# A change to a kernel

A Trainium2 kernel in raw Bass. Each change is traced through the code before it is run; then its result is given, and at the end why.

## The inputs

From the reference program:

~~~python
kernel_name = 'mk_prb_d1_jaxref_r4_eef77a'
_drawn_inputs = setup_inputs
def setup_inputs(seed: int=0):
    np.random.seed(seed)
    _w = jnp.asarray
    def _L0_attn_setup():
        import jax, jax.numpy as jnp
        import numpy as np
        B, T, D, H = (2, 512, 256, 16)
        DH = D // H
        ROPE_BASE = 10000.0
        def _rope(Xh, cos, sin):
            x0 = Xh[..., 0::2]
            x1 = Xh[..., 1::2]
            r0 = cos * x0 - sin * x1
            r1 = sin * x0 + cos * x1
            return jnp.stack((r0, r1), axis=-1).reshape(Xh.shape)
        key = jax.random.key(seed)
        ks = jax.random.split(key, 5)
        s = 1.0 / np.sqrt(D)
        return {'X': jax.random.normal(ks[0], (B, T, D), dtype=jnp.float32), 'W_q': jax.random.normal(ks[1], (D, D), dtype=jnp.float32) * s, 'W_k': jax.random.normal(ks[2], (D, D), dtype=jnp.float32) * s, 'W_v': jax.random.normal(ks[3], (D, D), dtype=jnp.float32) * s, 'W_o': jax.random.normal(ks[4], (D, D), dtype=jnp.float32) * s}
    _L0_attn_in = _L0_attn_setup()
    def _L0_ffn_setup():
        import jax, jax.numpy as jnp
        import numpy as np
        FP8_E4M3_MAX = 448.0
        def fake_quant_fp8(t):
            amax = jnp.max(jnp.abs(t))
            scale = FP8_E4M3_MAX / jnp.maximum(amax, 1e-12)
            q = (t * scale).astype(jnp.float8_e4m3fn).astype(jnp.float32)
            return q / scale
        key = jax.random.key(seed)
        k1, k2, k3 = jax.random.split(key, 3)
        d_in, d_out = (256, 256)
        x = jax.random.normal(k1, (4, 2048, d_in), dtype=jnp.float32)
        weight = jax.random.normal(k2, (d_out, d_in), dtype=jnp.float32) * (1.0 / np.sqrt(d_in))
        bias = jax.random.normal(k3, (d_out,), dtype=jnp.float32) * 0.01
        return {'x': x, 'weight': weight, 'bias': bias}
    _L0_ffn_in = _L0_ffn_setup()
    _d = {'L0_attn_X': _L0_attn_in['X'], 'L0_attn_W_q': _L0_attn_in['W_q'], 'L0_attn_W_k': _L0_attn_in['W_k'], 'L0_attn_W_v': _L0_attn_in['W_v'], 'L0_attn_W_o': _L0_attn_in['W_o'], 'L0_ffn_weight': _L0_ffn_in['weight'], 'L0_ffn_bias': _L0_ffn_in['bias']}
    _x0 = _d['L0_attn_X']
    _d['L0_attn_X'] = jax.random.normal(jax.random.fold_in(jax.random.key(seed), 1), (8, 512, 256), dtype=_x0.dtype)
    del _x0
    return _d
def setup_inputs(seed=0):
    import zlib
    import numpy as np
    out = dict(_drawn_inputs(seed))
    spreads = {}
    factors = {'L0_ffn_bias': 8.0}
    for name, (base, spread) in spreads.items():
        noise = np.random.default_rng([zlib.crc32(name.encode()), seed]).standard_normal(out[name].shape)
        drawn = base * np.exp(spread * noise) if base else spread * noise
        out[name] = jnp.asarray(drawn.astype(out[name].dtype))
    for name, factor in factors.items():
        out[name] = (out[name] * factor).astype(out[name].dtype)
    return out
~~~

## The kernel

This version passes the check below. Parts that the changes do not touch are left out, as marked.

~~~python
from contextlib import ExitStack
import numpy as np
import concourse.bass as bass
from concourse import mybir
F32 = mybir.dt.float32
BF16 = mybir.dt.bfloat16
F32R = mybir.dt.float32r
F16 = mybir.dt.float16
U32 = mybir.dt.uint32
ALU = mybir.AluOpType
ACT = mybir.ActivationFunctionType
AX = mybir.AxisListType
P = 128
NB, T, D = 8, 512, 256
H, DH = 16, 16
J = DH // 2
NQ = T // P
NC = D // P
HG = 4
NG = H // HG
SLOTS = 5 * NG
LEAD = 10
PAIR = 2 * T
SCALE = float(DH) ** -0.5
# ... lines 25 to 36 stand in the diff
ITEMS_UP_TO = [sum(len(MAX_BANKS[i % len(MAX_BANKS)]) for i in range(f + 1)) for f in range(BANKS)]
assert BANKS == 2 * SLOTS and ITEMS_UP_TO[-1] == ITEMS
OFFSETS = {("v", 0): 0, ("mt", 1): 1, ("v", 1): 2, ("o", 0): 23, ("o", 1): 24, ("o", 2): 25, ("o", 3): 26, ("mt", 2): 7,
           ("at", 0): 28, ("qk", 0): -32, ("at", 1): 29, ("qk", 1): -30, ("fin", 0): 31, ("at", 2): 32, ("mt", 3): 12,
# ... lines 41 to 55 stand in the diff
             for (kind, k), off in OFFSETS.items() for n in range(NB) if (kind, n) != ("qk", 0)]
    items += [(slot, len(order), kind, n, k) for slot, kind, n, k in SPREAD]
    return [(slot, kind, n, k) for slot, _, kind, n, k in sorted(items) if n < NB - 1 or kind not in ("o", "at", "fin")]
SHARED = schedule()
SHARED_BANK = {item[1:]: i % 2 for i, item in enumerate(SHARED)}
FIRST_SLOT, END_SLOT = -LEAD, SLOTS * NB + 3
HALVES = 2 * SLOTS
ST_BANK = [i % 2 for i in range(HALVES)]
ST_BEFORE = [i - 2 for i in range(HALVES)]
def shared_at(slot, *kinds):
    return [item[1:] for item in SHARED if item[0] == slot and item[1] in kinds]
def exponent_slot(slot):
    n, s = divmod(slot, SLOTS)
    return (n, s) if 0 <= n < NB else None
def maximum_slot(slot):
    return exponent_slot(slot + LEAD)
def batch_at(slot, offset, first=0):
    n, rest = divmod(slot - offset, SLOTS)
    return n if rest == 0 and first <= n < NB else None
def chain_at(slot, *step):
    if slot == EARLY_CHAIN[step]:
        return 1
    return batch_at(slot, CHAIN[step], 2)
def residual_at(slot, loop, last):
    for n in range(NB):
        if slot == SLOTS * n + (loop if n < NB - 1 else last):
            return n
    return None
# ... lines 84 to 90 stand in the diff
        eng.wait_ge(sem, count)
def unit_parts(u, half):
    if u < 2:
        return [(2 * u + half, 0, 0)]
    if u < 4:
        return [(2 * (u - 2) + half, 3, 0), (2 * (u - 2) + half, 1, P)]
    return [(2 * half + i, 2, 2 * P * i) for i in range(2)]
def attention_ffn_block(nc, x, wq, wk, wv, wo, wf, bias, cos, sin, out):
    with ExitStack() as ctx:
        def sb(name, shape, dt=F32):
            return ctx.enter_context(nc.sbuf_tensor(name, shape, dt))
        def pb(name, shape):
            return ctx.enter_context(nc.psum_tensor(name, shape, F32))
        def sem(name):
            return ctx.enter_context(nc.semaphore(name))
# ... lines 106 to 109 left out
        bias_sb = sb("bias_sb", [P, D])
        cos_sb = sb("cos_sb", [P, T])
        sin_sb = sb("sin_sb", [P, T])
        ident = sb("ident", [P, P])
# ... lines 114 to 128 stand in the diff
        rden = sb("rden", [P, H])
        attn = sb("attn", [P, NQ, D])
# ... lines 131 to 136 stand in the diff
        nmean = sb("nmean", [P, 2, NQ])
        half = sb("half", [P, NQ])
# ... lines 139 to 144 left out
        amax_b = sb("amax_b", [P, 2])
        inv = sb("inv", [P, 2])
# ... lines 147 to 156 stand in the diff
            if n < NB - 1 or qb < 2:
                return attnT[:, qb % 2]
            return rot[:, qb - 2, 0:D].rearrange("p (c n) -> p c n", c=NC)
# ... lines 160 to 164 left out
        st_ps = [pb(f"st_ps{i}", [P, T]) for i in range(2)]
        s_ps = [pb(f"s_ps{i}", [P, T]) for i in range(3)]
        o_ps = pb("o_ps", [P, T])
        m_ps = [pb(f"m_ps{i}", [P, T]) for i in range(2)]
        shared = {item: m_ps[bank] for item, bank in SHARED_BANK.items()}
# ... lines 170 to 176 stand in the diff
        x_in = [sem(f"x_in{n}") for n in range(NB)]
        res_in = sem("res_in")
        parts_out = [sem(f"parts_out{w}") for w in range(2)]
        early_out = [sem(f"early_out{w}") for w in range(2)]
        first_in = [sem(f"first_in{g}") for g in range(2)]
        stack_in = [sem(f"stack_in{i}") for i in range(2)]
        shift_in = [sem(f"shift_in{i}") for i in range(2)]
        y_out = sem("y_out")
        consts = sem("consts")
# ... lines 186 to 188 left out
        ln_rstd = sem("ln_rstd")
        xn_done = sem("xn_done")
        xn_turned = sem("xn_turned")
        xnT_copied = sem("xnT_copied")
# ... lines 193 to 196 left out
        w_high = sem("w_high")
        w_split = sem("w_split")
# ... lines 199 to 204 stand in the diff
        pv_done = sem("pv_done")
        exp_done = sem("exp_done")
        max_done = sem("max_done")
        roped = sem("roped")
        v_copied = sem("v_copied")
        heads_copied = sem("heads_copied")
        recip_done = sem("recip_done")
# ... lines 212 to 217 stand in the diff
        max_begun = sem("max_begun")
        mask_begun = sem("mask_begun")
# ... lines 220 to 227 stand in the diff
        qc_done = sem("qc_done")
        qw_done = sem("qw_done")
# ... lines 230 to 236 stand in the diff
            return [(0, 1), (1, 2)] if n == 0 else [(0, 2)]
        def rotate(eng, n, w):
            eng.wait_ge(roped, 4 * n + 2 * w + 2)
            if n > 0:
                eng.wait_ge(low_done[1 - w], 2 * (n + w))
            if (n, w) == (1, 0):
                eng.wait_ge(low_done[0], 2)
# ... lines 244 to 259 stand in the diff
        def _(eng):
            def load_x(n):
                eng.dma_start(x_of(n), x[n].rearrange("(n p) d -> p n d", p=P)).then_inc(x_in[n], 16)
            def write_parts(n, w):
                eng.wait_ge(low_done[w], 2 * n + 2)
# ... lines 265 to 294 stand in the diff
                    wait_past(eng, y_out, 16 * n)
                else:
                    eng.wait_ge(rotated[1], 2 * NB)
                eng.dma_start(residual_of(n)[:, :, :], x[n].rearrange("(n p) d -> p n d", p=P)).then_inc(res_in, 16)
# ... lines 299 to 315 left out
            for dst, src in ((wf_sb, wf), (wv_sb[:, :, :], wv), (wo_sb[:, :, :], wo)):
                eng.dma_start(dst, src.rearrange("(c p) n -> p c n", p=P)).then_inc(w_in, 16)
# ... lines 318 to 320 left out
            for g in range(2):
                for w in range(2):
                    read_stack(0, w, 0, slice(HG * g, HG * (g + 1)), first_in[g])
            for w in range(2):
                read_stack(0, w, 1)
            for slot in range(FIRST_SLOT, END_SLOT):
                n = residual_at(slot, 20, 14)
                if n is not None:
                    load_residual(n)
                for g, off in enumerate((-3, 2, 8, 13)):
                    n = batch_at(slot, off)
                    if n is not None:
                        shift_rows(n, g)
                for w in range(2):
                    n = chain_at(slot, "write", w)
                    if n is not None:
                        write_parts(n, w)
                for i, w in ((0, 0), (0, 1), (1, 0), (1, 1)):
# ... lines 339 to 345 stand in the diff
            eng.wait_ge(y_out, 16 * (NB - 1 + NQ))
        @block.gpsimd
        def _(eng):
            eng.memset(ident[:, :], 0.0).then_inc(consts, 1)
            eng.memset(half[:, :], -0.5).then_inc(consts, 1)
            eng.memset(causal[:, :], 0.0).then_inc(consts, 1)
# ... lines 352 to 355 left out
            eng.affine_select(out=causal[:, T - P:T], in_=causal[:, T - P:T], compare_op=ALU.is_ge, fill=NEG,
                              base=0, pattern=[[-1, P]], channel_multiplier=1).then_inc(consts, 1)
            def invert(n):
                p = n % 2
                eng.wait_ge(ln_ve, 2 * n + 2)
                wait_past(eng, xn_done, NQ * (n - 1))
                eng.tensor_tensor(rstd[:, p, :], ve[:, p, :], half[:, :], ALU.pow).then_inc(ln_rstd, 1)
# ... lines 363 to 370 stand in the diff
                eng.tensor_tensor(parts_of[:, 1], raw, parts_of[:, 0].bitcast(F32), ALU.subtract).then_inc(w_split, 1)
            def split_x(n):
                eng.wait_ge(x_high, n)
                wait_past(eng, full["qk"], 4 * n if n > 1 else 0)
# ... lines 375 to 392 left out
            eng.wait_ge(consts, 7)
            invert(0)
            eng.wait_ge(ln_rstd, 2)
            fill_ones(1)
            eng.wait_ge(consts, 8)
            invert(1)
# ... lines 399 to 416 stand in the diff
                if n is not None:
                    split_x(n)
# ... lines 419 to 431 stand in the diff
                    eng.tensor_tensor(wf_q[:, :, :].rearrange("p c n -> p (c n)"), qv[:, 0:nw], qe[:, 0:nw],
                                      ALU.subtract).then_inc(wquant, 1)
                for n in quant_at(slot, "qw"):
                    eng.wait_ge(qc_done, n + 1)
                    eng.tensor_tensor(qv[:, :], qv[:, :], qe[:, :], ALU.add).then_inc(qw_done, 1)
                for n in quant_at(slot, "xq"):
                    eng.wait_ge(qw_done, n + 1)
                    if n < NB - 1:
                        wait_past(eng, full["fin"], 4 * n)
                    else:
# ... lines 442 to 447 stand in the diff
                    eng.tensor_tensor(residual_of(n)[:, :, :], residual_of(n)[:, :, :],
                                      bias_sb[:, None, :].to_broadcast([P, NQ, D]), ALU.add)\
                       .then_inc(res_done, 1)
        @block.vector
        def _(eng):
            def statistics(*batches):
                for n in batches:
                    eng.wait_ge(x_in[n], 16)
                    for t in range(NQ):
                        eng.bn_stats(stats[:, n % 2, t, :], x_of(n)[:, t, :]).then_inc(ln_stat, 1)
                for n in batches:
                    eng.wait_ge(ln_stat, NQ * (n + 1))
                    eng.sem_inc(agg_begun)
                    for t in range(NQ):
                        eng.bn_aggr(mv_b[:, n % 2, t, :], stats[:, n % 2, t, :]).then_inc(ln_agg, 1)
                for n in batches:
                    p = n % 2
                    eng.wait_ge(ln_agg, NQ * (n + 1))
                    wait_past(eng, ln_rstd, 2 * (n - 1))
                    eng.tensor_scalar(ve[:, p, :], mv_b[:, p, :, 1], EPS, None, ALU.add).then_inc(ln_ve, 1)
                    eng.tensor_scalar(nmean[:, p, :], mv_b[:, p, :, 0], -1.0, None, ALU.mult).then_inc(ln_ve, 1)
            def largest(n):
                eng.wait_ge(xnT_copied, 2 * (n + 1))
                eng.tensor_reduce(amax[:, n:n + 1], x_of(n), AX.XY, ALU.max,
                                  apply_absolute_value=True).then_inc(amax_done, 1)
            def rope(n, k, bank):
                r, w = k % 2, k // 2
                eng.wait_ge(full["qk"], 4 * n + k + 1)
# ... lines 476 to 483 stand in the diff
                    eng.wait_ge(w_in, 16 * 4)
                    eng.tensor_reduce(amax[:, NB:NB + 1], wf_sb[:, :, :], AX.XY, ALU.max,
                                      apply_absolute_value=True).then_inc(amax_done, 1)
                    eng.wait_ge(amax_done, NB + 1)
                    eng.tensor_reduce(amax2[:, 0:1], amax[:, 0:NB], AX.X, ALU.max).then_inc(amax_done, 1)
# ... lines 489 to 496 left out
                if s == 19:
                    eng.wait_ge(full["spread"], 2)
# ... lines 499 to 501 left out
                    eng.reciprocal(inv[:, :], amax_b[:, :]).then_inc(wquant, 1)
                    eng.tensor_scalar(unscale[:, :], amax_b[:, :], 1.0 / FP8_MAX, None, ALU.mult).then_inc(wquant, 1)
# ... lines 504 to 510 stand in the diff
                    eng.wait_ge(qw_exp, 1)
                    eng.tensor_scalar(qe[:, 0:nw], qe[:, 0:nw], 2.0 ** -6, 1.5 * 2.0 ** 20, ALU.max, ALU.mult)\
                       .then_inc(wquant, 1)
            def row_max(n, f):
                pair, m = divmod(f, len(MAX_BANKS))
                at = BANKS * n + f
# ... lines 517 to 536 left out
            def finish(n, qb, bank):
# ... lines 538 to 540 left out
                eng.scalar_tensor_tensor(out=residual_of(n)[:, qb, :], in0=bank[:, 0:D], scalar=both[:, 0:1],
                                         in1=residual_of(n)[:, qb, :], op0=ALU.mult, op1=ALU.add)\
                   .then_inc(fin_done, 1)
            def split_max(n, g, bank):
                c = NG * n + g
                rows = ITEMS // NG
# ... lines 547 to 586 stand in the diff
                                      ALU.bitwise_and).then_inc(qe_done, 1)
                for n in quant_at(slot, "qc"):
                    eng.wait_ge(qe_done, n + 1)
                    eng.tensor_scalar(qe[:, :], qe[:, :], 2.0 ** -6, 1.5 * 2.0 ** 20, ALU.max, ALU.mult)\
# ... lines 591 to 596 left out
        def _(eng):
            def normalise(n):
                p = n % 2
                eng.wait_ge(ln_rstd, 2 * n + 2)
                for t in range(NQ):
                    eng.activation(x_of(n)[:, t, :], x_of(n)[:, t, :], ACT.Identity, bias=shift_x[:, p, t:t + 1],
                                   scale=rstd[:, p, t:t + 1]).then_inc(xn_done, 1)
            def copy_turned(n):
                eng.wait_ge(xn_turned, 2 * n + 2)
                for c in range(NC):
                    eng.copy(xnT[:, n, c, :], turn_ps[c][:, :]).then_inc(xnT_copied, 1)
            def high(n, w):
                wait_past(eng, parts_out[w], 16 * n)
# ... lines 610 to 620 stand in the diff
                g, u = divmod(s, 5)
                if n > 0 or g > 0:
                    eng.wait_ge(pv_done, 8 * n + 2 * (g - 1) + (1, 1, 2, 2, 2)[u])
# ... lines 624 to 630 stand in the diff
                    wait_past(eng, pv_done, 8 * n)
                eng.copy(v_sb[:, 2 * i:2 * i + 2, :, 0:DH],
                         bank[:, :].rearrange("p (k h w) -> p k h w", k=2, h=H)).then_inc(v_copied, 1)
            def copy_heads(n, g):
                eng.wait_ge(pv_done, 8 * n + 2 * (g + 1))
# ... lines 636 to 641 stand in the diff
                    wait_past(eng, full["fin"], 4 * n + max(qb - 1, 0))
                elif qb < 2:
                    eng.wait_ge(full["fin"], 4 * n)
                else:
                    eng.wait_ge(low_done[1], 2 * NB)
# ... lines 647 to 649 left out
            normalise(0)
            eng.wait_ge(w_qk_in, 16 * 2)
            for parts_of, raw in zip(w_parts, (wq_sb, wk_sb)):
# ... lines 653 to 672 stand in the diff
                at = exponent_slot(slot)
                if at is not None:
                    exp(*at)
                for n in [n for n, at_slot in TURN_SLOT.items() if at_slot == slot]:
# ... lines 677 to 683 stand in the diff
                    eng.mul(wo_sb[:, :, :], wo_sb[:, :, :], scale[:, 0:1]).then_inc(wo_scaled, 1)
                    eng.wait_ge(wo_scaled, 1)
                    eng.mul(wo_sb[:, :, :], wo_sb[:, :, :], scale[:, 1:2]).then_inc(wo_scaled, 1)
# ... lines 687 to 693 left out
                if n is not None:
                    copy_heads(n, NG - 1)
                for n, i in [(n, i) for _, n, i in shared_at(slot - 1, "v")]:
# ... lines 697 to 710 stand in the diff
        def _(eng):
            eng.wait_ge(consts, 6)
            def keep_busy(count):
                for _ in range(count):
                    eng.matmul(s_ps[2][:, 0:P], ident[:, :], ident[:, :], start=True, stop=True)
            def turn_rows(n):
                eng.wait_ge(xn_done, NQ * (n + 1))
                for c in range(NC):
                    wait_past(eng, xnT_copied, 2 * (n - 1) + c + 1)
                    for t in range(NQ):
                        mm = eng.transpose(turn_ps[c][:, t * P:(t + 1) * P], x_of(n)[:, t, c * P:(c + 1) * P],
                                           ident[:, :])
                    mm.then_inc(xn_turned, 1)
            def project_whole(k):
# ... lines 725 to 728 left out
                for c in range(NC):
                    mm = eng.matmul(first_ps[k][:, :], w[:, c, k % 2, :], xnT[:, 0, c, :],
                                    start=(c == 0), stop=(c == NC - 1))
                mm.then_inc(full["qk"], 1)
            def project(n, k, bank):
# ... lines 734 to 736 left out
                for i, (wp, xp, c) in enumerate(terms):
# ... lines 738 to 774 stand in the diff
                    for c in range(NC):
                        mm = eng.matmul(bank[:, t * D:(t + 1) * D], xnT[:, n, c, (2 * i + t) * P:(2 * i + t + 1) * P],
                                        wv_sb[:, c, :], start=(c == 0), stop=(c == NC - 1))
                return mm
            def turn_heads(n, qb, bank):
                eng.wait_ge(heads_copied, 4 * n + 4)
                for g in range(NG):
                    mm = eng.transpose(bank[:, g * P:(g + 1) * P], heads[:, g, qb * P:(qb + 1) * P],
# ... lines 783 to 839 left out
            def bank_free(item):
                kind, n, k = item
                at = [i[1:] for i in SHARED].index(item)
                if at >= 2:
                    kind, n, k = SHARED[at - 2][1:]
                    if kind == "spread":
                        eng.wait_ge(wquant, 1 + 2 * k)
                    else:
                        done, per = reader[kind]
                        eng.wait_ge(done, per * n + k + 1)
                else:
                    eng.wait_ge(roped, at + 1)
# ... lines 852 to 863 stand in the diff
            eng.wait_ge(parts_out[1], 16)
            keep_busy(10)
            for slot in range(FIRST_SLOT, END_SLOT):
                if slot == 0:
# ... lines 868 to 883 stand in the diff
                    bank_free(item)
                    do[item[0]](item[1], item[2], shared[item]).then_inc(full[item[0]], 1)
# ... lines 886 to 931 left out
~~~

## The check

Each version is built for the chip and then run in the instruction-level simulator with its race detector on. The run must end, and the outputs must be finite and agree with the reference within bounds. A version can fail by a data race, a semaphore race, a deadlock, NaN or inf, wrong values, a read of memory that it has not written, or a refusal by the build. The simulator fills memory that was never written with NaN and refuses most reads of bytes that still belong to an earlier tile.

## Change 1, to the kernel above

~~~diff
--- before.py
+++ after.py
@@ -25,12 +25,14 @@
 EPS = 1e-5
 FP8_MAX = 448.0
 NEG = -3.0e38
-Q_PARTS = ((0, 1), (0, 1, 2), (0,))
-K_PARTS = ((0, 1, 2), (0,), (0, 1))
+Q_PARTS = ((0,), (0, 1))
+K_PARTS = ((0, 1), (0,))
 HALF_STACK = 16 * (len(Q_PARTS) + len(K_PARTS))
-ROWS = 6 * DH
+ROWS = 3 * DH
+HALF, HH = P // 2, H // 2
 VW = DH + 1
 SHIFT = 2
+ONE_EXP, RANGE_EXP = 15, 4
 MAX_BANKS = [[(0, 3, 0)], [(0, 0, 0), (0, 2, P)], [(1, 3, 0)], [(1, 0, 0), (1, 2, P)], [(0, 1, 0), (1, 1, 2 * P)]]
 BANKS = H // 2 * len(MAX_BANKS)
 ITEMS = H * NQ
@@ -41,15 +43,13 @@
            ("qk", 2): -27, ("fin", 1): 34, ("at", 3): 34, ("qk", 3): -25, ("fin", 2): 36, ("mt", 0): -4, ("fin", 3): 38}
 SPREAD = [(17, "spread", 0, 0), (19, "spread", 0, 1)]
 EARLY = {("qk", 0): -7, ("qk", 1): -6, ("qk", 2): -5, ("qk", 3): -4}
-CHAIN = {("rotate", 0): -29, ("high", 0): -28, ("remainder", 0): -27, ("middle", 0): -26, ("low", 0): -25,
-         ("write", 0): -24, ("rotate", 1): -24, ("high", 1): -23, ("remainder", 1): -22, ("middle", 1): -20,
-         ("low", 1): -19, ("write", 1): -18, ("read", 0, 0): -20, ("read", 0, 1): -16, ("read", 1, 0): -12,
+CHAIN = {("rotate", 0): -29, ("high", 0): -28, ("low", 0): -26, ("write", 0): -25, ("rotate", 1): -24, ("high", 1): -23,
+         ("low", 1): -21, ("write", 1): -20, ("read", 0, 0): -19, ("read", 0, 1): -16, ("read", 1, 0): -12,
          ("read", 1, 1): -11}
-EARLY_CHAIN = {("rotate", 0): -5, ("high", 0): -5, ("remainder", 0): -4, ("middle", 0): -4, ("low", 0): -3,
-               ("write", 0): -2, ("rotate", 1): -2, ("high", 1): -2, ("remainder", 1): 0,
-               ("middle", 1): 2, ("low", 1): 3, ("write", 1): 4, ("read", 0, 0): -1,
-               ("read", 0, 1): 6, ("read", 1, 0): 8, ("read", 1, 1): 9}
-TURN_SLOT = {3: -LEAD, 4: -LEAD + 1, 5: -LEAD + 2, 6: -LEAD + 4, 7: -LEAD + 6}
+EARLY_CHAIN = {("rotate", 0): -5, ("high", 0): -5, ("low", 0): -4, ("write", 0): -3, ("rotate", 1): -2, ("high", 1): -2,
+               ("low", 1): -1, ("write", 1): 0, ("read", 0, 0): -1, ("read", 0, 1): 3, ("read", 1, 0): 9,
+               ("read", 1, 1): 10}
+TURN_SLOT = {2: -LEAD, 3: -LEAD + 1, 4: -LEAD + 2, 5: -LEAD + 3, 6: -LEAD + 5, 7: -LEAD + 7}
 def schedule():
     order = {key: i for i, key in enumerate(OFFSETS)}
     items = [(EARLY[kind, k] if (kind, n) == ("qk", 1) else SLOTS * n + off, order[kind, k], kind, n, k)
@@ -84,7 +84,7 @@
 QUANT_STEPS = ("qv", "qe", "qc", "qw", "xq")
 def quant_at(slot, step):
     k = QUANT_STEPS.index(step)
-    first, last, loop = (24, 25, 27, 28, 30), (6, 7, 11, 12, 14), (16, 17, 21, 22, 24)
+    first, last, loop = (24, 25, 26, 27, 28), (6, 7, 11, 12, 14), (16, 17, 21, 22, 24)
     return [n for n in range(NB) if SLOTS * n + (first if n == 0 else last if n == NB - 1 else loop)[k] == slot]
 def wait_past(eng, sem, count):
     if not (isinstance(count, int) and count <= 0):
@@ -114,15 +114,15 @@
         ones2 = sb("ones2", [2, P])
         causal = sb("causal", [P, T], BF16)
         xnT = sb("xnT", [P, NB, NC, T])
-        q_st = sb("q_st", [P, 2, H, T], F16)
-        k_st = sb("k_st", [P, 2, H, T], F16)
+        q_st = sb("q_st", [P, 2, HH, T], F16)
+        k_st = sb("k_st", [P, 2, HH, T], F16)
         v_sb = sb("v_sb", [P, NQ, H, VW])
         prob = [sb(f"prob{u}", [P, PAIR]) for u in range(5)]
         heads = sb("heads", [P, NG, T])
         prod = sb("prod", [P, 4, T])
         rot = sb("rot", [P, 2, T])
         x_parts = sb("x_parts", [P, 2, NC, T], F32R)
-        parts = sb("parts", [P, 2, 3, 2, T], F16)
+        parts = sb("parts", [P, 2, 2, 2, T], F16)
         scratch = sb("scratch", [P, 3, T], BF16)
         rowmax = sb("rowmax", [P, ITEMS])
         shift = sb("shift", [ITEMS // NG, SHIFT, P], F16)
@@ -131,6 +131,7 @@
         attnT = sb("attnT", [P, 2, NC, P])
         x_res = sb("x_res", [P, NQ, D])
         xq = sb("xq", [P, NC, T], BF16)
+        y_part = sb("y_part", [P, 2, D])
         stats = sb("stats", [P, 2, NQ, 6])
         mv_b = sb("mv_b", [P, 2, NQ, 2])
         ve = sb("ve", [P, 2, NQ])
@@ -147,10 +148,23 @@
         scale = sb("scale", [P, 2])
         unscale = sb("unscale", [P, 2])
         both = sb("both", [P, 1])
+        w_max = sb("w_max", [P, 2])
+        w_max_r = sb("w_max_r", [2, 1])
+        w_max_d = sb("w_max_d", [2, 2])
+        w_exp = sb("w_exp", [P, 2])
+        w_inv = sb("w_inv", [P, 2])
+        qk_scale = sb("qk_scale", [P, 2])
+        exp_scale = sb("exp_scale", [P, 1])
         qv = sb("qv", [P, NC * T])
         qe = sb("qe", [P, NC * T])
         def xq_of(n):
-            return xq if n < NB - 1 else parts[:, 0, 0]
+            return xq if n < NB - 1 else parts[:, 0, 0].bitcast(BF16)
+        def q_rows(n, h, rows, cols):
+            lo = HALF * (h // HH)
+            return q_st[lo:lo + rows, n % 2, h % HH, cols]
+        def k_rows(n, h, rows, cols):
+            lo = HALF * (h // HH)
+            return k_st[lo:lo + rows, n % 2, h % HH, cols]
         def residual_of(n):
             return x_res if n < NB - 1 else prod[:, 0:2, :].rearrange("p a (u d) -> p (a u) d", d=D)
         def attnT_of(n, qb):
@@ -170,7 +184,8 @@
         first_ps = m_ps + s_ps[0:2]
         tail_o, tail_at = s_ps + m_ps[0:1], m_ps[1:2] + st_ps + [o_ps]
         turn_ps = (st_ps[0], o_ps)
-        qk_dram = nc.dram_tensor("qk_parts", [2, 2, 3, 2, J, H, T], F16, kind="Internal").ap()
+        w_max_ps = st_ps[1]
+        qk_dram = nc.dram_tensor("qk_parts", [2, 2, 2, 2, J, H, T], F16, kind="Internal").ap()
         w_qk_in = sem("w_qk_in")
         cos_in = sem("cos_in")
         w_in = sem("w_in")
@@ -199,6 +214,8 @@
         x_high = sem("x_high")
         x_split = sem("x_split")
         wo_scaled = sem("wo_scaled")
+        w_max_done = sem("w_max_done")
+        w_max_full = sem("w_max_full")
         st_full = sem("st_full")
         s_full = sem("s_full")
         full = {k: sem(f"{k}_full") for k in ("qk", "v", "o", "at", "fin", "mt", "spread")}
@@ -212,6 +229,7 @@
         normed = sem("normed")
         at_copied = sem("at_copied")
         fin_done = sem("fin_done")
+        y_scaled = sem("y_scaled")
         shift_hi = sem("shift_hi")
         shift_done = sem("shift_done")
         masked = sem("masked")
@@ -220,8 +238,6 @@
         agg_begun = sem("agg_begun")
         rotated = [sem(f"rotated{w}") for w in range(2)]
         hi_done = [sem(f"hi_done{w}") for w in range(2)]
-        rem_done = [sem(f"rem_done{w}") for w in range(2)]
-        mid_done = [sem(f"mid_done{w}") for w in range(2)]
         low_done = [sem(f"low_done{w}") for w in range(2)]
         qv_done = sem("qv_done")
         qe_done = sem("qe_done")
@@ -230,7 +246,7 @@
         xq_done = sem("xq_done")
         res_done = sem("res_done")
         reader = {"qk": (roped, 4), "v": (v_copied, 2), "o": (normed, 4), "at": (at_copied, 4),
-                  "fin": (fin_done, 4), "mt": (shift_done, 4)}
+                  "fin": (y_scaled, 4), "mt": (shift_done, 4)}
         def rotated_in(n, w):
             return heads[:, 0:2, :] if (n, w) == (0, 1) else rot[:, :, :]
         def halves(n):
@@ -244,16 +260,11 @@
             dst = rotated_in(n, w)
             eng.tensor_tensor(dst[:, 0, :], prod[:, 0, :], prod[:, 2, :], ALU.subtract).then_inc(rotated[w], 1)
             eng.tensor_tensor(dst[:, 1, :], prod[:, 1, :], prod[:, 3, :], ALU.add).then_inc(rotated[w], 1)
-        def remainder(eng, n, w):
+        def low(eng, n, w):
             for a, z in halves(n):
                 eng.wait_ge(rotated[w], 2 * n + z)
                 eng.wait_ge(hi_done[w], 2 * n + z)
-                buf = rotated_in(n, w)[:, a:z, :]
-                eng.tensor_tensor(buf, buf, parts[:, w, 0, a:z, :], ALU.subtract).then_inc(rem_done[w], z - a)
-        def low(eng, n, w):
-            for a, z in halves(n):
-                eng.wait_ge(mid_done[w], 2 * n + z)
-                eng.tensor_tensor(parts[:, w, 2, a:z, :], rotated_in(n, w)[:, a:z, :], parts[:, w, 1, a:z, :],
+                eng.tensor_tensor(parts[:, w, 1, a:z, :], rotated_in(n, w)[:, a:z, :], parts[:, w, 0, a:z, :],
                                   ALU.subtract).then_inc(low_done[w], z - a)
         block = ctx.enter_context(nc.Block())
         @block.sync
@@ -265,30 +276,31 @@
                 eng.dma_start(qk_dram[n % 2, w].rearrange("t r j h n -> (j h) (t r) n"),
                               parts[:, w].rearrange("p t r n -> p (t r) n")).then_inc(parts_out[w], 16)
             def write_first(w):
-                for t, (done, out_) in enumerate(((hi_done, early_out), (mid_done, early_out), (low_done, parts_out))):
+                for t, (done, out_) in enumerate(((hi_done, early_out), (low_done, parts_out))):
                     eng.wait_ge(done[w], 2)
                     eng.dma_start(qk_dram[0, w].rearrange("t r j h n -> (j h) t r n")[:, t],
                                   parts[:, w, t]).then_inc(out_[w], 16)
             def read_stack(n, w, i, heads_of=None, done=None):
                 eng.wait_ge(parts_out[w], 16 * (n + 1))
                 if n == 0:
-                    eng.wait_ge(early_out[w], 32)
+                    eng.wait_ge(early_out[w], 16)
                 if n >= 2:
                     eng.wait_ge(st_full, HALVES * (n - 2) + HALVES // 2 * (i + 1))
                 dst, runs = ((q_st, Q_PARTS), (k_st, K_PARTS))[w]
                 src = qk_dram[n % 2, w].rearrange("t r j h n -> (t r j) h n")
                 heads_of, done = heads_of or slice(H // 2 * i, H // 2 * (i + 1)), done or stack_in[i]
-                row = 0
+                row, at = HALF * i, slice(heads_of.start - HH * i, heads_of.stop - HH * i)
                 for run_ in runs:
                     rows = DH * len(run_)
-                    eng.dma_start(dst[row:row + rows, n % 2, heads_of, :],
+                    eng.dma_start(dst[row:row + rows, n % 2, at, :],
                                   src[DH * run_[0]:DH * run_[0] + rows, heads_of, :]).then_inc(done, 16)
                     row += rows
             def shift_rows(n, g):
                 c = NG * n + g
                 eng.wait_ge(shift_done, c + 1)
+                row, at = HALF * (g * HG // HH) + ROWS, g * HG % HH
                 for t in range(SHIFT):
-                    eng.dma_start(q_st[ROWS + t:ROWS + t + 1, n % 2, g * HG:(g + 1) * HG, :],
+                    eng.dma_start(q_st[row + t:row + t + 1, n % 2, at:at + HG, :],
                                   shift[:, t, :]).then_inc(shift_in[c % 2], 16)
             def load_residual(n):
                 if n < NB - 1:
@@ -339,7 +351,7 @@
                     n = chain_at(slot, "read", i, w)
                     if n is not None:
                         read_stack(n, w, i)
-                n = batch_at(slot, 39)
+                n = batch_at(slot, 40)
                 if n is not None and n < NB - 1:
                     store(n)
             store(NB - 1)
@@ -363,8 +375,8 @@
                 eng.wait_ge(ln_rstd, 2 * n + 1)
                 eng.tensor_tensor(shift_x[:, p, :], nmean[:, p, :], rstd[:, p, :], ALU.mult).then_inc(ln_rstd, 1)
             def fill_ones(par):
-                eng.memset(k_st[ROWS:ROWS + SHIFT, par, :, :].rearrange("p h t -> p (h t)").bitcast(F32),
-                           float(np.array([0x3F803F80], np.uint32).view(np.float32)[0])).then_inc(consts, 1)
+                eng.memset(k_st[:, par, :, :].rearrange("p h t -> p (h t)").bitcast(F32),
+                           float(np.array([2.0 ** ONE_EXP] * 2, np.float16).view(np.float32)[0])).then_inc(consts, 1)
             def split_weights(w):
                 parts_of, raw = ((w_parts[0], wq_sb), (w_parts[1], wk_sb))[w]
                 eng.wait_ge(w_high, w + 1)
@@ -399,18 +411,14 @@
             eng.wait_ge(ln_rstd, 4)
             split_weights(0)
             eng.wait_ge(w_split, 1)
-            invert(2)
-            eng.wait_ge(ln_rstd, 6)
             split_weights(1)
             eng.wait_ge(w_split, 2)
             eng.memset(v_sb[:, :, :, :], 1.0).then_inc(consts, 1)
             eng.wait_ge(consts, 9)
             eng.wait_ge(low_done[1], 2)
-            invert(3)
-            invert(4)
             split_x(1)
-            invert(5)
-            invert(6)
+            for n in range(2, 6):
+                invert(n)
             for slot in range(FIRST_SLOT, END_SLOT):
                 at = exponent_slot(slot)
                 n = batch_at(slot, -34, 2)
@@ -419,13 +427,13 @@
                 if at is not None:
                     mask(*at)
                 if slot == -LEAD + 2:
+                    invert(6)
                     invert(7)
-                for name, step, w in (("rotate", rotate, 0), ("remainder", remainder, 0), ("low", low, 0),
-                                      ("rotate", rotate, 1), ("remainder", remainder, 1), ("low", low, 1)):
+                for name, step, w in (("rotate", rotate, 0), ("low", low, 0), ("rotate", rotate, 1), ("low", low, 1)):
                     n = chain_at(slot, name, w)
                     if n is not None:
                         step(eng, n, w)
-                if slot == 23:
+                if slot == 22:
                     eng.wait_ge(wquant, 8)
                     eng.tensor_tensor(qv[:, 0:nw], qv[:, 0:nw], qe[:, 0:nw], ALU.add).then_inc(wquant, 1)
                     eng.wait_ge(wquant, 9)
@@ -442,6 +450,12 @@
                         eng.wait_ge(parts_out[0], 16 * NB)
                     eng.tensor_tensor(xq_of(n)[:, :, :].rearrange("p c t -> p (c t)"), qv[:, :], qe[:, :],
                                       ALU.subtract).then_inc(xq_done, 1)
+                for n, qb in [(n, qb) for _, n, qb in shared_at(slot - 1, "fin")]:
+                    if qb == 0:
+                        eng.wait_ge(res_done, n + 1)
+                    eng.wait_ge(y_scaled, 4 * n + qb + 1)
+                    eng.tensor_tensor(residual_of(n)[:, qb, :], residual_of(n)[:, qb, :], y_part[:, qb % 2, :],
+                                      ALU.add).then_inc(fin_done, 1)
                 n = residual_at(slot, 29, 17)
                 if n is not None:
                     eng.wait_ge(res_in, 16 * (n + 1))
@@ -476,8 +490,10 @@
                 if r == 0:
                     wait_past(eng, rotated[1 - w], 2 * (n + w))
                 a, c = (prod[:, 0, :], prod[:, 1, :]) if r == 0 else (prod[:, 3, :], prod[:, 2, :])
-                eng.tensor_tensor(a, bank[:, :], cos_sb[:, :], ALU.mult)
-                eng.tensor_tensor(c, bank[:, :], sin_sb[:, :], ALU.mult).then_inc(roped, 1)
+                to_range = qk_scale[:, w:w + 1]
+                eng.scalar_tensor_tensor(out=a, in0=bank[:, :], scalar=to_range, in1=cos_sb[:, :], op0=ALU.mult, op1=ALU.mult)
+                eng.scalar_tensor_tensor(out=c, in0=bank[:, :], scalar=to_range, in1=sin_sb[:, :], op0=ALU.mult, op1=ALU.mult)\
+                   .then_inc(roped, 1)
             def weight_step(s):
                 nw = NC * D
                 if s == 15:
@@ -504,7 +520,7 @@
                     eng.wait_ge(wquant, 5)
                     eng.tensor_scalar(scale[:, :], inv[:, :], FP8_MAX, None, ALU.mult).then_inc(wquant, 1)
                     eng.tensor_tensor(both[:, :], unscale[:, 0:1], unscale[:, 1:2], ALU.mult).then_inc(wquant, 1)
-                if s == 22:
+                if s == 21:
                     eng.wait_ge(wf_scaled, 1)
                     eng.tensor_scalar(qe[:, 0:nw].bitcast(U32), qv[:, 0:nw].bitcast(U32), 0x7F800000, None,
                                       ALU.bitwise_and).then_inc(qw_exp, 1)
@@ -547,40 +563,62 @@
                 eng.wait_ge(full["mt"], c + 1)
                 if c > 0:
                     eng.wait_ge(shift_in[(c - 1) % 2], 32 * ((c - 1) // 2 + 1))
-                eng.tensor_scalar(shift[:, 0, :], bank[0:rows, 0:P], -1.0, None, ALU.mult).then_inc(shift_hi, 1)
+                eng.tensor_scalar(shift[:, 0, :], bank[0:rows, 0:P], -2.0 ** -ONE_EXP, None, ALU.mult).then_inc(shift_hi, 1)
                 eng.wait_ge(shift_hi, c + 1)
-                eng.scalar_tensor_tensor(out=shift[:, 1, :], in0=bank[0:rows, 0:P], scalar=-1.0,
+                eng.scalar_tensor_tensor(out=shift[:, 1, :], in0=bank[0:rows, 0:P], scalar=-2.0 ** -ONE_EXP,
                                          in1=shift[:, 0, :], op0=ALU.mult, op1=ALU.subtract)\
                    .then_inc(shift_done, 1)
-            for n in range(3):
-                statistics(n)
-            largest(0)
+            def weights_largest():
+                eng.wait_ge(w_qk_in, 16 * 2)
+                eng.tensor_reduce(w_max[:, :], prob[2][:, :].rearrange("p (w e) -> p w e", w=2), AX.X, ALU.max,
+                                  apply_absolute_value=True).then_inc(w_max_done, 1)
+                eng.wait_ge(consts, 6)
+                eng.wait_ge(w_max_full, 1)
+                eng.tensor_reduce(w_max_r[:, :], w_max_ps[0:2, 0:P], AX.X, ALU.max).then_inc(w_max_done, 1)
+                eng.wait_ge(w_max_done, 2)
+                eng.tensor_scalar(w_max_d[:, :], ident[0:2, 0:2], w_max_r[:, 0:1], None, ALU.mult).then_inc(w_max_done, 1)
+            def weights_range():
+                eng.wait_ge(w_max_full, 2)
+                eng.tensor_scalar(w_exp[:, :].bitcast(U32), w_max_ps[:, 0:2].bitcast(U32), 0x7F800000, None,
+                                  ALU.bitwise_and).then_inc(w_max_done, 1)
+                eng.wait_ge(w_max_done, 4)
+                eng.tensor_scalar(w_exp[:, :], w_exp[:, :], 2.0 ** -60, None, ALU.max).then_inc(w_max_done, 1)
+                eng.wait_ge(w_max_done, 5)
+                eng.reciprocal(w_inv[:, :], w_exp[:, :]).then_inc(w_max_done, 1)
+                eng.tensor_scalar(exp_scale[:, :], w_exp[:, 0:1], w_exp[:, 1:2], SCALE * 4.0 ** -RANGE_EXP, ALU.mult,
+                                  ALU.mult).then_inc(w_max_done, 1)
+                eng.wait_ge(w_max_done, 6)
+                eng.tensor_scalar(qk_scale[:, :], w_inv[:, :], 2.0 ** RANGE_EXP, None, ALU.mult).then_inc(w_max_done, 1)
+                eng.wait_ge(w_max_done, 8)
+            statistics(0)
+            weights_largest()
+            statistics(1)
+            weights_range()
             eng.wait_ge(cos_in, 16 * 2)
             rope(0, 0, first_ps[0])
             rope(0, 1, first_ps[1])
             rotate(eng, 0, 0)
             rope(0, 2, first_ps[2])
-            remainder(eng, 0, 0)
+            low(eng, 0, 0)
             rope(0, 3, first_ps[3])
             rotate(eng, 0, 1)
-            low(eng, 0, 0)
-            remainder(eng, 0, 1)
             low(eng, 0, 1)
-            statistics(3, 4)
-            statistics(5, 6)
+            largest(0)
+            statistics(2, 3)
+            statistics(4, 5)
             for slot in range(FIRST_SLOT, END_SLOT):
                 at = maximum_slot(slot)
                 if at is not None:
                     n, s = at
                     row_max(n, 2 * s)
                     row_max(n, 2 * s + 1)
-                if slot == -LEAD + 2:
-                    statistics(7)
+                if slot == -LEAD + 1:
+                    statistics(6, 7)
                 if slot in range(2, 2 * NB, 2):
                     largest(slot // 2)
                 weight_step(slot)
-                for kind, n, k in shared_at(slot, "qk", "o", "fin", "mt"):
-                    {"qk": rope, "o": norm, "fin": finish, "mt": split_max}[kind](n, k, shared[kind, n, k])
+                for kind, n, k in shared_at(slot, "qk", "o", "mt"):
+                    {"qk": rope, "o": norm, "mt": split_max}[kind](n, k, shared[kind, n, k])
                 for n in quant_at(slot, "qe"):
                     eng.wait_ge(qv_done, n + 1)
                     eng.tensor_scalar(qe[:, :].bitcast(U32), qv[:, :].bitcast(U32), 0x7F800000, None,
@@ -610,11 +648,8 @@
                 for a, z in halves(n):
                     eng.wait_ge(rotated[w], 2 * n + z)
                     eng.copy(parts[:, w, 0, a:z, :], rotated_in(n, w)[:, a:z, :]).then_inc(hi_done[w], z - a)
-            def middle(n, w):
-                for a, z in halves(n):
-                    eng.wait_ge(rem_done[w], 2 * n + z)
-                    eng.copy(parts[:, w, 1, a:z, :], rotated_in(n, w)[:, a:z, :]).then_inc(mid_done[w], z - a)
             def high_x(n):
+                eng.wait_ge(xnT_copied, 2 * n + 2)
                 wait_past(eng, full["qk"], 4 * n if n > 1 else 0)
                 eng.copy(x_parts[:, 0], xnT[:, n]).then_inc(x_high, 1)
             def exp(n, s):
@@ -624,7 +659,7 @@
                 for half in range(2):
                     eng.wait_ge(st_full, 2 * (SLOTS * n + s) + half + 1)
                     eng.activation(prob[u][:, half * T:(half + 1) * T], st_ps[ST_BANK[2 * s + half]][:, :],
-                                   ACT.Exp, scale=SCALE).then_inc(exp_done, 1)
+                                   ACT.Exp, scale=exp_scale[:, 0:1]).then_inc(exp_done, 1)
             def copy_v(n, i, bank):
                 eng.wait_ge(full["v"], 2 * n + i + 1)
                 if i == 0:
@@ -636,6 +671,10 @@
                 if g == 0:
                     wait_past(eng, full["o"], 4 * n)
                 eng.copy(heads[:, g, :], o_ps[:, :]).then_inc(heads_copied, 1)
+            def scale_y(n, qb, bank):
+                eng.wait_ge(full["fin"], 4 * n + qb + 1)
+                wait_past(eng, fin_done, 4 * n + qb - 1)
+                eng.mul(y_part[:, qb % 2, :], bank[:, 0:D], both[:, 0:1]).then_inc(y_scaled, 1)
             def copy_at(n, qb, bank):
                 eng.wait_ge(full["at"], 4 * n + qb + 1)
                 if n < NB - 1:
@@ -653,20 +692,17 @@
                 eng.copy(parts_of[:, 0], raw).then_inc(w_high, 1)
             copy_turned(0)
             normalise(1)
-            normalise(2)
             high(0, 0)
             copy_turned(1)
-            middle(0, 0)
-            copy_turned(2)
             high(0, 1)
-            middle(0, 1)
             high_x(1)
+            normalise(2)
             normalise(3)
-            normalise(4)
             for slot in range(FIRST_SLOT, END_SLOT):
                 if slot == 0:
                     eng.wait_ge(w_split, 2)
                     eng.wait_ge(consts, 9)
+                    eng.wait_ge(w_max_done, 8)
                 n = batch_at(slot, -35, 2)
                 if n is not None:
                     high_x(n)
@@ -677,7 +713,7 @@
                     copy_turned(n)
                     if n + 2 < NB:
                         normalise(n + 2)
-                if slot == 21:
+                if slot == 20:
                     eng.wait_ge(wquant, 7)
                     eng.mul(qv[:, 0:nw], wf_sb[:, :, :].rearrange("p c n -> p (c n)"), scale[:, 1:2])\
                        .then_inc(wf_scaled, 1)
@@ -697,14 +733,16 @@
                     copy_v(n, i, shared["v", n, i])
                 for n, qb in [(n, qb) for _, n, qb in shared_at(slot, "at")]:
                     copy_at(n, qb, shared["at", n, qb])
+                for n, qb in [(n, qb) for _, n, qb in shared_at(slot, "fin")]:
+                    scale_y(n, qb, shared["fin", n, qb])
                 for g in range(NG - 1):
                     n = batch_at(slot, 5 * g + 7)
                     if n is not None:
                         copy_heads(n, g)
-                for name, step, w in (("high", high, 0), ("middle", middle, 0), ("high", high, 1), ("middle", middle, 1)):
-                    n = chain_at(slot, name, w)
+                for w in range(2):
+                    n = chain_at(slot, "high", w)
                     if n is not None:
-                        step(n, w)
+                        high(n, w)
             for qb in range(NQ):
                 copy_at(NB - 1, qb, tail_at[qb])
         @block.tensor
@@ -738,37 +776,44 @@
                     mm = eng.matmul(bank[:, :], w_parts[k // 2][:, wp, c, k % 2, :], x_parts[:, xp, c, :],
                                     start=(i == 0), stop=(i == len(terms) - 1))
                 return mm
-            def scores(n, s, between):
+            def attend(n, s, half, at):
                 g, u = divmod(s, 5)
-                if u == 0:
-                    c = NG * n + g
-                    eng.wait_ge(shift_in[c % 2], 32 * (c // 2 + 1))
+                i, units = 2 * s + half, unit_parts(u, half)
+                if at == 0:
+                    if u == 0 and half == 0:
+                        c = NG * n + g
+                        eng.wait_ge(shift_in[c % 2], 32 * (c // 2 + 1))
+                    wait_past(eng, exp_done, HALVES * n + ST_BEFORE[i] + 1)
+                j, kb, col = units[at]
+                h = g * HG + j
+                mm = eng.matmul(st_ps[ST_BANK[i]][:, col:col + T - kb * P],
+                                k_rows(n, h, ROWS + SHIFT, slice(kb * P, (kb + 1) * P)),
+                                q_rows(n, h, ROWS + SHIFT, slice(kb * P, T)), start=True, stop=True)
+                if at == len(units) - 1:
+                    mm.then_inc(st_full, 1)
+            def compare(n, f, at):
+                pair, m = divmod(f, len(MAX_BANKS))
+                if at == 0:
+                    if n == 0 and f in (0, BANKS // NG):
+                        eng.wait_ge(first_in[f // (BANKS // NG)], HALF_STACK)
+                    elif f % (BANKS // 2) == 0:
+                        i = f // (BANKS // 2)
+                        eng.wait_ge(stack_in[i], HALF_STACK * (n + i))
+                    wait_past(eng, max_done, ITEMS * n + (ITEMS_UP_TO[f - 3] if f >= 3 else ITEMS_UP_TO[f - 3] - ITEMS))
+                i, qb, col = MAX_BANKS[m][at]
+                h = 2 * pair + i
+                mm = eng.matmul(s_ps[(BANKS * n + f) % 3][:, col:col + (qb + 1) * P],
+                                q_rows(n, h, ROWS, slice(qb * P, (qb + 1) * P)),
+                                k_rows(n, h, ROWS, slice(0, (qb + 1) * P)), start=True, stop=True)
+                if at == len(MAX_BANKS[m]) - 1:
+                    mm.then_inc(s_full, 1)
+            def scores(at, ahead):
                 for half in range(2):
-                    i = 2 * s + half
-                    wait_past(eng, exp_done, HALVES * n + ST_BEFORE[i] + 1)
-                    for j, kb, col in unit_parts(u, half):
-                        h = g * HG + j
-                        mm = eng.matmul(st_ps[ST_BANK[i]][:, col:col + T - kb * P],
-                                        k_st[0:ROWS + SHIFT, n % 2, h, kb * P:(kb + 1) * P],
-                                        q_st[0:ROWS + SHIFT, n % 2, h, kb * P:T], start=True, stop=True)
-                    mm.then_inc(st_full, 1)
-                    if half == 0:
-                        between()
-            def scores_for_max(n, f):
-                pair, m = divmod(f, len(MAX_BANKS))
-                if n == 0 and f in (0, BANKS // NG):
-                    eng.wait_ge(first_in[f // (BANKS // NG)], HALF_STACK)
-                elif f % (BANKS // 2) == 0:
-                    i = f // (BANKS // 2)
-                    eng.wait_ge(stack_in[i], HALF_STACK * (n + i))
-                wait_past(eng, max_done, ITEMS * n + (ITEMS_UP_TO[f - 3] if f >= 3 else ITEMS_UP_TO[f - 3] - ITEMS))
-                bank = s_ps[(BANKS * n + f) % 3]
-                for i, qb, col in MAX_BANKS[m]:
-                    h = 2 * pair + i
-                    mm = eng.matmul(bank[:, col:col + (qb + 1) * P],
-                                    q_st[0:ROWS, n % 2, h, qb * P:(qb + 1) * P],
-                                    k_st[0:ROWS, n % 2, h, 0:(qb + 1) * P], start=True, stop=True)
-                mm.then_inc(s_full, 1)
+                    for i in range(2):
+                        if at is not None and i < len(unit_parts(at[1] % 5, half)):
+                            attend(*at, half, i)
+                        if ahead is not None and i < len(MAX_BANKS[(2 * ahead[1] + half) % len(MAX_BANKS)]):
+                            compare(ahead[0], 2 * ahead[1] + half, i)
             def project_v(n, i, bank):
                 eng.wait_ge(xnT_copied, 2 * n + 2)
                 for t in range(2):
@@ -852,12 +897,15 @@
             do = {"qk": project, "v": project_v, "o": turn_heads, "at": turn_attn, "fin": outputs,
                   "mt": turn_max, "spread": spread_maxima}
             keep_busy(22)
+            eng.wait_ge(w_max_done, 1)
+            eng.transpose(w_max_ps[0:2, 0:P], w_max[:, :], ident[:, :]).then_inc(w_max_full, 1)
             turn_rows(0)
-            keep_busy(6)
+            eng.wait_ge(w_max_done, 3)
+            eng.matmul(w_max_ps[:, 0:2], ones2[:, :], w_max_d[:, :], start=True, stop=True).then_inc(w_max_full, 1)
+            keep_busy(4)
             for k in range(4):
                 project_whole(k)
             turn_rows(1)
-            turn_rows(2)
             keep_busy(20)
             eng.wait_ge(low_done[1], 2)
             keep_busy(16)
@@ -868,16 +916,7 @@
                     eng.wait_ge(xnT_copied, 2 * NB)
                     eng.wait_ge(consts, 9)
                     eng.wait_ge(w_in, 16 * 4)
-                at, ahead = exponent_slot(slot), maximum_slot(slot)
-                def first_maximum():
-                    if ahead is not None:
-                        scores_for_max(ahead[0], 2 * ahead[1])
-                if at is not None:
-                    scores(*at, first_maximum)
-                else:
-                    first_maximum()
-                if ahead is not None:
-                    scores_for_max(ahead[0], 2 * ahead[1] + 1)
+                scores(exponent_slot(slot), maximum_slot(slot))
                 for n in [n for n, at_slot in TURN_SLOT.items() if at_slot == slot]:
                     turn_rows(n)
                 for item in shared_at(slot, *do):
~~~

### Trace

1. The diff, hunk by hunk.
 - Constants: Q/K parts go from three to two fp16 terms, `ROWS` becomes 48, `HALF` 64, `HH` 8. `CHAIN`, `EARLY_CHAIN`, `TURN_SLOT` and `quant_at` are retimed.
 - Buffers: `q_st`/`k_st` hold 8 heads per 64-partition half, `parts` shrinks, and `y_part`, `w_max*`, `w_exp`, `w_inv`, `qk_scale`, `exp_scale` are new. `w_max_ps` is `st_ps[1]`.
 - Semaphores: `w_max_done`, `w_max_full`, `y_scaled` are new; `rem_done`, `mid_done` are gone; `reader["fin"]` is now `y_scaled`.
 - Sync: `early_out` waits for 16, `read_stack` and `shift_rows` are re-addressed, and `batch_at(slot, 39)` becomes 40 for `store`.
 - GpSimd: `fill_ones` covers all of `k_st`, the inversions move, and the residual add takes `y_part`.
 - Vector: weight range, scaled `rope`, `split_max` by 2^-15; `fin` leaves its loop.
 - Scalar: `middle` removed, `scale_y` added, `exp` takes a pointer scale.
 - Tensor: weight-maximum transpose and matmul; `attend` and `compare` are interleaved.

2. Row algebra. Q rows are parts 0,0,1 and K rows 0,1,0, giving q0k0+q0k1+q1k0 in 48 rows. Rows 48 and 49 are shift times ones. The ones are 2^15 and the shift is scaled by -2^-15, so the product is minus the maximum. Q and K each carry 2^4/w_exp, and `exp_scale` is w_exp0·w_exp1·`SCALE`·4^-4, which undoes both. The values agree.

3. Do different row tiles meet in one PSUM bank? `compare` pairs heads 2·pair and 2·pair+1, always in one half; `attend` uses four heads of one half. Interleaved neighbours may be at partitions 0 and 64, but they write `s_ps` and `st_ps` respectively. The Trainium skill's PSUM page forbids different row tiles in one bank at once; these are different banks, and reuse waits on `max_done` or `exp_done`. Closed.

4. Counts for the stacks. Each `read_stack` issues 2 DMAs of 16, so Q plus K gives 64 = `HALF_STACK`. For n=0 the first semaphores reach 64 each, and `stack_in[1]` reaches 64, matching `HALF_STACK * (n + i)` at i=1. `early_out[w]` gets 16 from the high part, matching the wait. For i=1, heads 8..15 map to `at` 0..8 and rows from 64. Closed.

5. Does the wide memset of `k_st` race with its reads from DRAM? For parity 0, GpSimd waits `consts` 7 before `invert(0)`, which feeds `normalise(0)`, the projections, `rope`, `low_done` and `parts_out`. The memset carrying the seventh increment stands among left-out lines; the count fits. For parity 1, GpSimd waits `consts` 8 before it runs `low` for batch 1. Closed as far as printed.

6. Weight maxima. `w_max_done` goes 1, 2, 3 in `weights_largest` and 4 to 8 in `weights_range`. Tensor transposes after 1, Vector reduces after `w_max_full` 1, Tensor's matmul waits for 3, and Vector reads after `w_max_full` 2. `turn_rows(0)` between them needs only `statistics(0)`, which precedes `weights_largest`. There is no cycle here. Vector may read PSUM, with one tensor input there. `exp` waits for 8 at slot 0.

7. Startup order. `statistics(4, 5)` waits `ln_rstd` 6 and 8, from `invert(2)` and `invert(3)`; those need `xn_done` 4 and 8, from `normalise(0)` and `normalise(1)`. `invert(4)` and `invert(5)` need `normalise(2)` and `normalise(3)`, which Scalar runs before its loop. `invert(6)` and `invert(7)` need `normalise(4)` and `normalise(5)`, run at slots -10 and -9. No cycle.

8. The output path. `scale_y` waits `fin_done` 4n+qb-1, the add two items earlier, which is right for two `y_part` slots. GpSimd handles a `fin` one slot after it is issued: batch 0, qb 3 is issued at slot 38 and added at slot 39. This explains why `store` moves from 39 to 40.

9. Does the later store still precede whatever waits for it on the same queue? Sync's loop begins each slot with `n = residual_at(slot, 20, 14)` and `load_residual(n)`. For n < 7 this matches `slot == SLOTS * n + 20`, with `SLOTS` = 5·4 = 20. Inside, `if n < NB - 1:` is followed by `wait_past(eng, y_out, 16 * n)`.
 - n=0: slot 20, count 0, no wait.
 - n=1: slot 40, Sync waits for `y_out` 16.
 - n=6: slot 140, waits for 96.

10. Who raises `y_out` to 16? Each earlier `store` contributes 16, as the closing `eng.wait_ge(y_out, 16 * (NB - 1 + NQ))` agrees: 7 stores plus 4 for the last batch. `store(0)` is called by `n = batch_at(slot, 40)`, true at slot 40 for n=0. That call stands at the end of the slot body, after `load_residual`, `shift_rows`, `write_parts` and the reads. So at slot 40 Sync first waits for `y_out` ≥ 16, and the only DMA that can raise it is issued later in the same instruction stream.

11. Could another place issue the store? The printed calls to `store` are this one and `store(NB - 1)` after the loop, both on Sync. With the old offset, `store(0)` came at slot 39, one iteration before the wait at slot 40, so the old order held. The new one puts the wait first. Sync stops for good at slot 40; its later shift and stack DMAs never issue, so Tensor then stops on `shift_in`.

12. Another place, briefly: `fin_done` is now incremented by GpSimd for batches 0 to 6, while `finish` on Vector still carries an increment. The tail that may call it and its ordering are left out, so nothing is concluded there.

13. Weighing: the self-wait on Sync holds on every schedule and is met at slot 40, before any output tail. Ahead of it, the traced startup and stack counts show no printed fault. The forecast is a hang: Sync waiting on `y_out` for a store that stands behind the wait.

Verdict before the run: it deadlocks (chance of passing: 4 in 100).

### Result

The version deadlocked.

~~~text
DeadlockException: Deadlock detected!
simulate(): machine quiescent with 7 timeline(s) still parked — deadlock:
  Core 0: SP waits for an instruction of its own.
  Core 0: SP is stuck at I-167 (DMACopy, kernel.py:310): y_out (Sem122) is 0 and must be >= 16. SP I-171 (DMACopy, kernel.py:315) would add 16, but comes 2 instructions after this wait, on the same engine; 10 more instructions would add to it.
  Core 0: PE is stuck at I-5401 (EventSemaphore, just before kernel.py:789): shift_in1 (Sem121) is 128 and must be >= 160. SP I-177 (DMACopy, kernel.py:303) would add 16, but comes 6 instructions after I-167, where SP is stuck; 23 more instructions would add to it.
  Core 0: DVE is stuck at I-1899 (EventSemaphore, just before kernel.py:540): s_full (Sem143) is 110 and must be >= 111. PE I-5404 (Matmult, kernel.py:805) would add 1, but comes 2 instructions after I-5401, where PE is stuck; 209 more instructions would add to it.
  Core 0: ACT is stuck at I-3400 (Activation, kernel.py:661): st_full (Sem142) is 90 and must be >= 91. PE I-5402 (Matmult, kernel.py:789) would add 1, but comes 1 instruction after I-5401, where PE is stuck; 229 more instructions would add to it.
  Core 0: PL is stuck at I-648 (EventSemaphore, just before kernel.py:400): exp_done (Sem152) is 90 and must be >= 92. ACT I-3400 (Activation, kernel.py:661) would add 1, but ACT is stuck at it; 229 more instructions would add to it.
~~~

## Trying a fix

Steps 9 to 11 found it: SP is stuck at I-167 with `y_out` 0 of 16, its store I-171 two behind. The residual load must follow `store`, so offset 21. Likewise step 12's `finish` increment needs ordering after GpSimd's 28 `fin_done` increments.

~~~diff
--- before.py
+++ after.py
@@ -337,5 +337,5 @@
                 read_stack(0, w, 1)
             for slot in range(FIRST_SLOT, END_SLOT):
-                n = residual_at(slot, 20, 14)
+                n = residual_at(slot, 21, 14)
                 if n is not None:
                     load_residual(n)
@@ -552,4 +552,5 @@
                                   rden[:, :, None].to_broadcast([P, H, DH]), ALU.mult).then_inc(normed, 1)
             def finish(n, qb, bank):
+                eng.wait_ge(fin_done, 4 * n)
                 eng.wait_ge(full["fin"], 4 * n + qb + 1)
                 if qb == 0:
~~~

`store(0)` at slot 40 now precedes the load at slot 41, and the add that takes the residual stands at slot 49. The wait for 28 in `finish` puts Vector's increments after GpSimd's last add at slot 159, which `store(6)` counts; nothing printed that GpSimd needs there follows it. The risk is in the left-out tail and in what the hang hid after slot 40, a race or a wrong value; it weighs less than the cure. Chance of passing: 80 in 100.

The patched version passed the check.

The run confirms that the patched version completes and agrees with the reference; it was not run on a chip. The offset 21 cures the self-wait and gives up one slot of lead for the residual load. The wait in `finish` was not run alone. "Likewise step 12's `finish` increment needs ordering" is a guess at the left-out tail: no run showed a fault there, so the wait may be more order than needed.

## Why change 1 failed

A queue that waits for a count which only its own later instructions can complete stops; the rule comes from the code and the message. Before the change, `store` at offset 39 ended the slot before the load's slot, so the order inside one slot body never mattered.

A chip would hang too, since the Trainium skill's page on debugging hangs names an unsatisfiable semaphore wait as a cause.

The trace in hindsight. Steps 9 to 11 decided it and hold. The message confirms the count of 16, the order of the two on SP and the knock-on stop at `shift_in` named in step 11; the slot number comes from the code.

Step 5 rested partly on left-out lines for the seventh `consts` increment, and step 12 left open whether `finish` still runs and how it is ordered. The run's stop at slot 40 does not settle the last batch's tail. The patched version passes, but with a wait added to `finish`, so its pass does not show whether the tail was already ordered without it.

To carry over. When a retiming moves a store later in a slot loop, check each wait on that store's semaphore issued by the same queue: at equal slots, the order inside the loop body decides whether the increment precedes the wait.
